# A change to a kernel

A Trainium2 kernel in raw Bass. Each change is traced through the code before it is run; then its result is given, and at the end why.

## The inputs

The reference program's inputs, by name, type and shape:

~~~text
x: float32 [4, 256, 256]
ctx_512: float32 [4, 64, 64]
g_xattn: float32 [4]
g_ffn: float32 [4]
L0_xattn_Wq: float32 [2048, 256]
L0_xattn_w_kc_q: float32 [16, 128, 192]
L0_xattn_w_kc_kv: float32 [16, 128, 64]
L0_xattn_W_qr: float32 [16, 192, 64]
L0_xattn_W_kr: float32 [16, 64, 64]
L0_xattn_Wo: float32 [256, 2048]
L0_ffn_gate_w: float32 [16, 256]
L0_ffn_gate_b: float32 [16]
L0_ffn_w1: float32 [16, 176, 256]
L0_ffn_b1: float32 [16, 176]
L0_ffn_w2: float32 [16, 256, 176]
L0_ffn_b2: float32 [16, 256]
L0_ffn_w3: float32 [16, 176, 256]
L0_ffn_b3: float32 [16, 176]
L0_ffn_ws1: float32 [352, 256]
L0_ffn_bs1: float32 [352]
L0_ffn_ws2: float32 [256, 352]
L0_ffn_bs2: float32 [256]
L0_ffn_ws3: float32 [352, 256]
L0_ffn_bs3: float32 [352]
L1_xattn_Wq: float32 [2048, 256]
L1_xattn_w_kc_q: float32 [16, 128, 192]
L1_xattn_w_kc_kv: float32 [16, 128, 64]
L1_xattn_W_qr: float32 [16, 192, 64]
L1_xattn_W_kr: float32 [16, 64, 64]
L1_xattn_Wo: float32 [256, 2048]
L1_ffn_w1: float32 [1024, 256]
L1_ffn_b1: float32 [1024]
L1_ffn_w2: float32 [256, 1024]
L1_ffn_b2: float32 [256]
L2_xattn_Wq: float32 [256, 256]
L2_xattn_Wkv_expand: float32 [512, 64]
L2_xattn_Wout: float32 [256, 256]
L2_ffn_weight: float32 [256, 256]
L2_ffn_bias: float32 [256]
L3_xattn_Wq: float32 [256, 256]
L3_xattn_Wkv_expand: float32 [512, 64]
L3_xattn_Wout: float32 [256, 256]
L3_ffn_gate_w: float32 [256, 8]
L3_ffn_w_gate_up: float32 [8, 256, 1024]
L3_ffn_w_down: float32 [8, 512, 256]
L3_ffn_shared_gate_up: float32 [256, 1024]
L3_ffn_shared_down: float32 [512, 256]
~~~

## The kernel

This version passes the check below. Parts that the changes do not touch are left out, as marked.

~~~python
from contextlib import ExitStack
import numpy as np
import concourse.bass as bass
from concourse import mybir
P = 128
F32 = mybir.dt.float32
F32R = mybir.dt.float32r
BF16 = mybir.dt.bfloat16
I32 = mybir.dt.int32
ALU = mybir.AluOpType
ACT = mybir.ActivationFunctionType
AX = mybir.AxisListType.X
B, S, D = 4, 256, 256
L, DC = 64, 64
T = B * S // P
# ... lines 16 to 18 left out
NP = H // 2
# ... lines 20 to 51 left out
        self.sem, self.n, self.grow = sem, 0, None
# ... lines 53 to 56 left out
    def wait(self, eng, n=None):
# ... lines 58 to 69 left out
def program(nc, A, out, DR):
    with ExitStack() as top:
        phase = [""]
        def sbuf(ctx, name, shape, dt=F32):
            return ctx.enter_context(nc.sbuf_tensor(phase[0] + name, shape, dt))
        def kept(ctx, name, shape, dt=F32):
# ... lines 76 to 78 left out
        def psum(ctx, name, shape, dt=F32):
            return ctx.enter_context(nc.psum_tensor(phase[0] + name, shape, dt))
        used = []
        def sem(ctx, name):
            used.append(nc.alloc_semaphore(phase[0] + name))
            return used[-1]
# ... lines 85 to 88 left out
        X = sbuf(top, "X", [P, T, D])
        XN = sbuf(top, "XN", [P, T, D])
# ... lines 91 to 96 left out
        MOM = sbuf(top, "MOM", [P, T, 2])
        STD = sbuf(top, "STD", [P, T])
        RSTD = sbuf(top, "RSTD", [P, T])
# ... lines 100 to 105 left out
        def measure(dve, stats, t):
            dve.bn_stats(STATS[:, t, :], X[:, t, :]).then_inc(stats, 1)
            dve.wait_ge(stats, t + 1)
            return dve.bn_aggr(MOM[:, t, :], STATS[:, t, :])
        with ExitStack() as ctx:
# ... lines 111 to 123 left out
            with nc.Block() as block:
                @block.sync
                def _(sp):
                    for dst, src in ((graw, "gates"), (IDENT, "ident"), (kvt, "kvT"), (kvs, "kvT_swapped"), (kcos, "kcos"), (ksin, "ksin")):
                        sp.dma_start(dst[:, :], A[src]).then_inc(loaded, 16)
                    sp.dma_start(X[:, :, :], A["x"].rearrange("(t p) d -> p t d", p=P)).then_inc(x_loaded, 16)
# ... lines 130 to 142 left out
                def _(dve):
# ... lines 144 to 154 left out
                    rope.inc(dve.tensor_tensor(KV[1][:, :], kvt[:, :], KV[0][:, :].bitcast(F32), ALU.subtract))
# ... lines 156 to 163 left out
                    for t in range(T):
                        measure(dve, x_stats, t)
# ... lines 166 to 171 left out
        def early_root(act, measured, rooted):
            act.wait_ge(measured, T // 2)
            act.activation(STD[:, 0:T // 2], MOM[:, 0:T // 2, 1], ACT.Sqrt, bias=EPS[:, 0:1]).then_inc(rooted, 1)
        def early_norm(dve, rooted):
            dve.wait_ge(rooted, 1)
            dve.reciprocal(RSTD[:, 0:T // 2], STD[:, 0:T // 2]).then_inc(rooted, 1)
            dve.wait_ge(rooted, 2)
            for t in range(T // 2):
                dve.tensor_scalar(XN[:, t, :], X[:, t, :], MOM[:, t, 0:1], RSTD[:, t:t + 1], ALU.subtract, ALU.mult)
        def norm(ctx, tag, banks, rooted=0, normalised=0):
            std_ready = sem(ctx, f"{tag}_std_ready")
            stats = Count(sem(ctx, f"{tag}_norm_steps"))
            xn_ready = sem(ctx, f"{tag}_xn_ready")
            xt_turned = sem(ctx, f"{tag}_xt_turned")
            xt_hi = sem(ctx, f"{tag}_xt_hi")
            xt_ready = sem(ctx, f"{tag}_xt_ready")
            def half(j):
                return slice(j // 2 * HALF, j // 2 * HALF + HALF)
            def vector(dve):
                for h in range(normalised, 2):
                    tiles = slice(T // 2 * h, T // 2 * (h + 1))
                    if h >= rooted:
                        dve.wait_ge(std_ready, h + 1 - rooted)
                    stats.inc(dve.reciprocal(RSTD[:, tiles], STD[:, tiles]))
                    stats.wait(dve)
                    for t in range(T // 2 * h, T // 2 * (h + 1)):
                        dve.tensor_scalar(XN[:, t, :], X[:, t, :], MOM[:, t, 0:1], RSTD[:, t:t + 1],
                                          ALU.subtract, ALU.mult).then_inc(xn_ready, 1)
            def vector_low(dve):
                for j in range(4):
                    dve.wait_ge(xt_hi, j + 1)
                    dve.tensor_tensor(xt[1][:, j % 2, half(j)], banks[j], xt[0][:, j % 2, half(j)].bitcast(F32),
                                      ALU.subtract).then_inc(xt_ready, 1)
            def deviation(act):
                for h in range(rooted, 2):
                    tiles = slice(T // 2 * h, T // 2 * (h + 1))
                    act.activation(STD[:, tiles], MOM[:, tiles, 1], ACT.Sqrt, bias=EPS[:, 0:1]).then_inc(std_ready, 1)
            def scalar(act, banks_of=range(4)):
                for j in banks_of:
                    act.wait_ge(xt_turned, j + 1)
                    act.activation(xt[0][:, j % 2, half(j)], banks[j], ACT.Copy).then_inc(xt_hi, 1)
            def tensor(pe):
                for j in range(4):
                    if j // 2 >= normalised:
                        pe.wait_ge(xn_ready, T // 2 * (j // 2 + 1 - normalised))
                    for q in range(T // 2):
                        t = j // 2 * (T // 2) + q
                        last = pe.transpose(banks[j][:, q * P:(q + 1) * P], XN[:, t, (j % 2) * P:(j % 2 + 1) * P], IDENT[:, :])
                    last.then_inc(xt_turned, 1)
            return dict(vector=vector, vector_low=vector_low, deviation=deviation, scalar=scalar, tensor=tensor, ready=xt_ready, xn_ready=xn_ready, xn_count=T - T // 2 * normalised)
        def latent_rope(Y, AT):
            with ExitStack() as ctx:
                W = sbuf(ctx, "W", [P, PAIR_END])
                WS = split(ctx, "WS", [P, PAIR_END])
                G = split(ctx, "G", [P, 2 * CQ])
                C = split(ctx, "C", [P, KD, 2 * CQ])
                U = sbuf(ctx, "U", [P, 3, B, 2 * L])
                COS = sbuf(ctx, "COS", [P, 3, S])
                SIN = sbuf(ctx, "SIN", [P, 3, S])
                RP = sbuf(ctx, "RP", [P, 3, 2, HALF])
                RS = sbuf(ctx, "RS", [P, 2, 2, HALF])
                SM = sbuf(ctx, "SM", [P, 4, H])
                DIFF = XN[:, 0:4, :].rearrange("p t d -> p (t d)")
                PROB = XN[:, 4:8, :].rearrange("p t d -> p (t d)")
                def wide(ap):
                    return ap.rearrange("p (n l) -> p n l", l=L)
                QB = psum(ctx, "QB", [P, 4, 512])
# ... lines 239 to 242 left out
                nrm = norm(ctx, "a0", [QB[:, j, :] for j in range(4)])
                tables = sem(ctx, "tables")
                SECTIONS = (slice(O_WQ, O_KR), slice(O_KR, O_CK), slice(O_CK, PAIR_END))
# ... lines 246 to 278 left out
                with nc.Block() as block:
# ... lines 280 to 292 left out
                    def _(pool):
                        def low(p, c):
                            pool.wait_ge(w_hi[c], p + 1)
                            pool.tensor_tensor(WS[1][:, SECTIONS[c]], W[:, SECTIONS[c]], WS[0][:, SECTIONS[c]].bitcast(F32), ALU.subtract).then_inc(w_lo[c], 1)
# ... lines 297 to 303 left out
                        def normalise(p, age=3):
                            pool.wait_ge(ssum, 2 * p + 2)
                            if age > 2:
                                pool.wait_ge(turned, p)
                            pool.tensor_tensor(wide(PROB), wide(DIFF), SM[:, 2, :].unsqueeze(2).broadcast_to((P, H, L)), ALU.mult).then_inc(normed, 1)
                        for c in range(3):
                            low(0, c)
                        def step(p, age=3, last=False):
                            if age > 1:
                                normalise(p - 2, age)
# ... lines 314 to 322 left out
                        normalise(NP - 2)
                        normalise(NP - 1)
                    @block.scalar
                    def _(act):
# ... lines 327 to 352 left out
                        nrm["deviation"](act)
                        for c in range(3):
                            high(0, c, True)
                        nrm["scalar"](act)
# ... lines 357 to 378 left out
                    def _(dve):
                        nrm["vector"](dve)
                        nrm["vector_low"](dve)
                        def query_weights(p):
                            for h in range(2):
                                dve.wait_ge(c_hi, 2 * p + h + 1)
                                dve.tensor_tensor(mixed(1, h), made(h), mixed(0, h).bitcast(F32), ALU.subtract).then_inc(c_lo, 1)
                        def key_value_weights(p):
                            for k in range(2):
# ... lines 388 to 390 left out
                                dve.tensor_tensor(low, src, high.bitcast(F32), ALU.subtract).then_inc(gy_lo, 1)
# ... lines 392 to 402 left out
                        def mul_rest(p, fresh=False):
# ... lines 404 to 410 left out
                            for a, b in ((slice(0, 64), slice(64, P)), (slice(64, P), slice(0, 64))):
                                dve.tensor_tensor(by_place(RS[a, 0, :, :]), by_place(QB[b, 0:2, :]), SIN[b, 2, :].unsqueeze(1).broadcast_to((64, B, S)), ALU.mult).then_inc(rope_mul, 1)
                        def shift(p, first=False):
# ... lines 414 to 418 left out
                            dve.tensor_tensor(wide(DIFF), wide(SCORES), SM[:, 0, :].unsqueeze(2).broadcast_to((P, H, L)), ALU.subtract).then_inc(shifted, 1)
                        def sums(p):
# ... lines 421 to 423 left out
                            dve.reciprocal(SM[:, 2, :], SM[:, 1, :]).then_inc(ssum, 1)
                        def at_low(p):
                            dve.wait_ge(at_hi, p + 1)
                            dve.tensor_tensor(AT[1][:, bass.ds(p * B * S, B * S)], TURNED, AT[0][:, bass.ds(p * B * S, B * S)].bitcast(F32), ALU.subtract).then_inc(at_lo, 1)
# ... lines 428 to 448 left out
                    def _(pe):
                        nrm["tensor"](pe)
                        pe.wait_ge(nrm["ready"], 4)
# ... lines 452 to 535 left out
        def latent_out(Y, AT, gate):
            with ExitStack() as ctx:
# ... lines 538 to 541 left out
                out_ps, added, stats = sem(ctx, "out_in_psum"), sem(ctx, "added"), sem(ctx, "stats")
                measured, rooted = sem(ctx, "measured"), sem(ctx, "first_roots")
                ROUNDS = NP // 2
                with nc.Block() as block:
                    @block.tensor
                    def _(pe):
                        def values(b):
                            for r in range(ROUNDS):
                                n = b * ROUNDS + r
# ... lines 551 to 558 left out
                        for b in range(B):
                            if b + 1 < B:
                                values(b + 1)
                            pe.wait_ge(z_lo, ROUNDS * (b + 1))
                            for t in range(TB * b, TB * (b + 1)):
                                if t >= 2:
                                    pe.wait_ge(added, t - 1)
                                for pair in range(NP):
                                    at = slice(pair * B * S + t * P, pair * B * S + (t + 1) * P)
# ... lines 568 to 571 left out
                    def _(act):
                        for n in range(B * ROUNDS):
                            b, r = divmod(n, ROUNDS)
# ... lines 575 to 578 left out
                        early_root(act, measured, rooted)
                    @block.vector
                    def _(dve):
                        def low(b):
                            for r in range(ROUNDS):
                                n = b * ROUNDS + r
                                at = slice(2 * r * D, 2 * (r + 1) * D)
                                dve.wait_ge(z_hi, n + 1)
                                dve.tensor_tensor(Z[1][:, b % 2, at], ZP[:, n % 4, :], Z[0][:, b % 2, at].bitcast(F32), ALU.subtract).then_inc(z_lo, 1)
                        low(0)
                        for b in range(B):
                            if b + 1 < B:
                                low(b + 1)
                            for t in range(TB * b, TB * (b + 1)):
                                dve.wait_ge(out_ps, t + 1)
                                dve.scalar_tensor_tensor(out=X[:, t, :], in0=OP[:, t % 2, 0:D], scalar=GATE[:, gate:gate + 1], in1=X[:, t, :],
                                                         op0=ALU.mult, op1=ALU.add).then_inc(added, 1)
                                dve.wait_ge(added, t + 1)
                                measure(dve, stats, t).then_inc(measured, 1)
                                if t == T - 2:
                                    early_norm(dve, rooted)
        def latent_chain(GS, Y, W, WB, SUM, stage_in, scatter, scattered):
            with ExitStack() as ctx:
                AF = sbuf(ctx, "AF", [P, 2, 2, 192])
                KVF = sbuf(ctx, "KVF", [DC, B * L])
                BT = sbuf(ctx, "BT", [P, 2, D])
# ... lines 605 to 611 stand in the diff
                w_in = [[sem(ctx, f"w_in_{c}_{i}") for i in range(2)] for c in range(3)]
                padded, kv_whole = sem(ctx, "a_padded"), sem(ctx, "kv_whole")
                a_ps, a_sb = sem(ctx, "a_in_psum"), sem(ctx, "a_copied")
                kr_ps, kr_sb = sem(ctx, "keys_in_psum"), sem(ctx, "keys_copied")
                bt_ps, bt_sb = sem(ctx, "bt_in_psum"), sem(ctx, "bt_copied")
# ... lines 617 to 623 stand in the diff
                    return GS[i][:, :, :, (4 * g + h) * L:(4 * g + h + 1) * L]
                def g_bank(h):
                    return GB[:, h, :].rearrange("p (k b l) -> p k b l", k=KD, b=B)
                with nc.Block() as block:
                    @block.sync
                    def _(sp):
                        def weights(g):
                            for c, rows, cols in SECTIONS:
                                if g >= 2:
                                    sp.wait_ge((kr_ps, bt_ps, y_ps)[c], g - 1)
                                sp.dma_start(W2[g % 2][0:rows, :, cols], A["L1_pairs"][2 * g:2 * g + 2, 0:rows, cols].rearrange("a p n -> p a n")).then_inc(w_in[c][g % 2], 16)
                        weights(1)
                        weights(2)
                        for i in range(2):
                            sp.wait_ge(sums_done[i], 16 * ((TILES0 + 1 - i) // 2))
                        for half in range(2):
                            tiles = slice(T // 2 * half, T // 2 * (half + 1))
                            for dst, src in ((SUM, "sum_a"), (XN, "sum_b")):
                                sp.dma_start(dst[:, tiles, :], DR[src].rearrange("(t p) d -> p t d", p=P)[:, tiles, :]).then_inc(taken[half], 16)
                        weights(3)
                    @block.gpsimd
                    def _(pool):
                        pool.memset(AF[:, :, :, :].rearrange("p a j n -> p (a j n)"), 0.0).then_inc(padded, 1)
                        pool.tensor_tensor(KVF[:, :], KV[0][0:DC, :].bitcast(F32), KV[1][0:DC, :].bitcast(F32), ALU.add).then_inc(kv_whole, 1)
                        for i in range(scattered, TILES0):
                            scatter(pool, i)
# ... lines 650 to 655 stand in the diff
                            act.wait_ge(kr_ps, g + 1)
                            if g > 0:
                                act.wait_ge(g_ps, 4 * g)
# ... lines 659 to 664 stand in the diff
                        act.wait_ge(measured, T)
                        nrm["deviation"](act)
# ... lines 667 to 692 stand in the diff
                    def _(pe):
                        def step(g):
                            def w(a, c, n, rows=P):
                                return W2[g % 2][0:rows, a, c:c + n]
                            loads = 16 * ((g + 1) // 2)
                            if g == 0:
                                pe.wait_ge(stage_in, 48)
                            else:
                                pe.wait_ge(w_in[0][g % 2], loads)
                            if g > 0:
                                pe.wait_ge(a_sb, g)
                            for a in range(2):
                                for j in range(2):
                                    for q in range(2):
                                        last = pe.matmul(PB[:, 0, (2 * a + j) * R:(2 * a + j + 1) * R], w(a, F_CQ + (2 * j + q) * K, K, ROT), w(a, F_QR + (2 * j + q) * R, R, ROT), start=q == 0, stop=q == 1)
# ... lines 708 to 712 left out
                            for a in range(2):
                                last = pe.matmul(PB[:, 1, a * 256:(a + 1) * 256], w(a, F_KR, 2 * R, DC), KVF[:, :], start=True, stop=True)
# ... lines 715 to 720 left out
                            for a in range(2):
                                for j in range(2):
                                    last = pe.matmul(PB[:, 2, a * D:(a + 1) * D], AF[:, a, :, :].rearrange("p j n -> p (j n)")[:, P * j:P * (j + 1)], w(a, F_WQ + D * j, D), start=j == 0, stop=j == 1)
# ... lines 724 to 726 left out
                            if g > 0:
                                pe.wait_ge(y_lo, g)
                            for a in range(2):
                                for j in range(2):
                                    last = pe.matmul(PB[:, 3, a * D:(a + 1) * D], w(a, F_CK + P * j, P), w(a, F_WO + D * j, D), start=j == 0, stop=j == 1)
                            last.then_inc(y_ps, 1)
                            pe.wait_ge(bt_sb, g + 1)
                            pe.wait_ge(kr_sb, g + 1)
                            for a in range(2):
                                for j in range(2):
                                    h = 2 * a + j
                                    if g > 0:
                                        pe.wait_ge(g_lo, 4 * (g - 1) + h + 1)
                                    for k in range(KD):
                                        last = pe.matmul(GB[:, h, k * 256:(k + 1) * 256], BT[R * j:R * (j + 1), a, k * P:(k + 1) * P], KR[R * j:R * (j + 1), a, :], start=True, stop=True)
# ... lines 742 to 748 stand in the diff
                Z = split(ctx, "Z", [P, 2, NP * D])
                DIFF = XN[:, :, :].rearrange("p t d -> p (t d)").rearrange("p (a n) -> p a n", a=2)
                PROB = sbuf(ctx, "PROB", [P, 2, H * L])
                AT = split(ctx, "ATT", [P, 2, NP * P])
                SM = sbuf(ctx, "SM", [P, 2, 3, H])
                MAGNITUDES = sbuf(ctx, "MAGNITUDES", [P, 1024])
                summed = sem(ctx, f"{tag}_weights_summed")
                SC = psum(ctx, "SC", [P, 2, 512])
                TR = psum(ctx, "TR", [P, 2, 512])
                ZP = psum(ctx, "ZP", [P, 2, 512])
                OP = psum(ctx, "OP", [P, 2, 512])
# ... lines 760 to 763 left out
                out_ps, added = sem(ctx, f"{tag}_out_in_psum"), sem(ctx, f"{tag}_added")
                stats, measured, rooted = (sem(ctx, f"{tag}_{s}") for s in ("stats", "measured", "first_roots"))
                fetched = sem(ctx, f"{tag}_fetched")
                ROUNDS = NP // 2
# ... lines 768 to 773 left out
                with nc.Block() as block:
# ... lines 775 to 779 left out
                    def _(pe):
# ... lines 781 to 791 left out
                        def value(n):
                            b, r = divmod(n, ROUNDS)
# ... lines 794 to 806 left out
                        def mix(t):
                            pe.wait_ge(at_lo, t + 1)
                            pe.wait_ge(z_lo, ROUNDS * (t // TB + 1))
                            if t >= 2:
                                pe.wait_ge(added, t - 1)
# ... lines 812 to 826 left out
                    def _(act):
                        def z_high(n):
                            b, r = divmod(n, ROUNDS)
# ... lines 830 to 850 left out
                        early_root(act, measured, rooted)
# ... lines 852 to 859 left out
                    def _(dve):
                        def z_low(n):
                            b, r = divmod(n, ROUNDS)
                            at = slice(2 * r * D, 2 * (r + 1) * D)
                            dve.wait_ge(z_hi, n + 1)
                            dve.tensor_tensor(Z[1][:, b % 2, at], ZP[:, n % 2, :], Z[0][:, b % 2, at].bitcast(F32), ALU.subtract).then_inc(z_lo, 1)
                        def shift(t):
# ... lines 867 to 872 left out
                            dve.tensor_tensor(wide(DIFF[:, t % 2, :]), src, SM[:, t % 2, 0, :].unsqueeze(2).broadcast_to((P, H, L)), ALU.subtract).then_inc(shifted, 1)
                        def sums(t):
# ... lines 875 to 877 left out
                            dve.reciprocal(SM[:, t % 2, 2, :], SM[:, t % 2, 1, :]).then_inc(ssum, 1)
                        def add(t):
                            dve.wait_ge(out_ps, t + 1)
                            dve.scalar_tensor_tensor(out=X[:, t, :], in0=OP[:, t % 2, 0:D], scalar=GATE[:, gate:gate + 1], in1=X[:, t, :],
                                                     op0=ALU.mult, op1=ALU.add).then_inc(added, 1)
                            dve.wait_ge(added, t + 1)
                            measure(dve, stats, t).then_inc(measured, 1)
                        for i in range(T + 2):
                            if i >= 3:
                                add(i - 3)
                            if i == T + 1:
                                dve.wait_ge(normed, T)
                                early_norm(dve, rooted)
# ... lines 891 to 894 left out
                            if 1 <= i <= T:
                                at = (i - 1) % 2
                                dve.wait_ge(at_hi, i)
                                dve.tensor_tensor(AT[1][:, at, :], flat(TR), AT[0][:, at, :].bitcast(F32), ALU.subtract).then_inc(at_lo, 1)
# ... lines 899 to 901 left out
        def plain_attend(tag, gate, CW, QO, MASKH, CWS, WQ, VB, following=None, next_weights=None, normalised=0):
            with ExitStack() as ctx:
# ... lines 904 to 912 left out
                SC = psum(ctx, "SC", [P, 4, 512])
# ... lines 914 to 916 left out
                nrm = norm(ctx, tag, [SC[:, j, :] for j in range(4)], 1, normalised)
# ... lines 918 to 926 left out
                out_ps, added, stats = (sem(ctx, f"{tag}_{s}") for s in ("out_in_psum", "added", "stats"))
                measured, rooted = sem(ctx, f"{tag}_measured"), sem(ctx, f"{tag}_first_roots")
# ... lines 929 to 940 left out
                def keys_at(b, j):
                    return slice(j * B * L + b * L, j * B * L + (b + 1) * L)
                with nc.Block() as block:
# ... lines 944 to 951 left out
                    def _(pe):
# ... lines 953 to 963 left out
                        nrm["tensor"](pe)
                        for u in range(4):
                            half, j = divmod(u, 2)
                            pe.wait_ge(nrm["ready"], 2 * (half + 1))
# ... lines 968 to 1008 left out
                        def turn_context(t):
                            pe.wait_ge(scaled, t + 1)
                            if t >= 1:
                                pe.wait_ge(added, t)
# ... lines 1013 to 1034 left out
                    def _(act):
                        nrm["deviation"](act)
                        act.wait_ge(kv_ps, 1)
                        act.activation(KH[:, :], TR[:, 0, :], ACT.Copy).then_inc(k_hi, 1)
                        for n in range(2):
                            act.wait_ge(kv_ps, n + 2)
                            for b in (2 * n, 2 * n + 1):
                                for a in range(2):
                                    rows = slice(64 * a, 64 * a + 64)
# ... lines 1044 to 1046 left out
                            nrm["scalar"](act, (2 * n, 2 * n + 1))
# ... lines 1048 to 1051 left out
                        for i in range(STEPS):
# ... lines 1053 to 1064 left out
                            if i == T:
                                early_root(act, measured, rooted)
# ... lines 1067 to 1070 left out
                    def _(pool):
# ... lines 1072 to 1077 left out
                        if following:
# ... lines 1079 to 1082 left out
                            pool.tensor_tensor(CWS[1][:, :], CW[:, :], CWS[0][:, :].bitcast(F32), ALU.subtract).then_inc(w_split, 1)
# ... lines 1084 to 1086 left out
                            pool.tensor_tensor(WQ[1][:, :, :], QO[:, 0:2, :], WQ[0][:, :, :].bitcast(F32), ALU.subtract).then_inc(w_split, 1)
                    @block.vector
                    def _(dve):
                        nrm["vector"](dve)
                        dve.wait_ge(k_hi, 1)
                        dve.tensor_tensor(KL[:, :], TR[:, 0, :], KH[:, :].bitcast(F32), ALU.subtract).then_inc(k_lo, 1)
# ... lines 1093 to 1096 left out
                        nrm["vector_low"](dve)
                        keys(0)
                        for u in range(4):
                            half, j = divmod(u, 2)
                            at = slice(half * HALF, (half + 1) * HALF)
                            dve.wait_ge(q_hi, u + 1)
                            dve.tensor_tensor(QT[1][:, j, at], QBANK[u], QT[0][:, j, at].bitcast(F32), ALU.subtract).then_inc(q_lo, 1)
                        def shift(t):
# ... lines 1105 to 1109 left out
                            dve.tensor_tensor(wide(E[:, t % 4, :]), wide(scores(t)), SM[:, t % 2, 0, :].unsqueeze(2).broadcast_to((P, H, L)), ALU.subtract).then_inc(shifted, 1)
                        def scale(t):
# ... lines 1112 to 1114 left out
                            dve.reciprocal(SM[:, t % 2, 1, :].rearrange("p (q a) -> p q a", a=2), SUMS).then_inc(inverse, 1)
# ... lines 1116 to 1118 left out
                        def add(t):
                            dve.wait_ge(out_ps, t + 1)
                            dve.scalar_tensor_tensor(out=X[:, t, :], in0=OP[:, D:2 * D], scalar=GATE[:, gate:gate + 1], in1=X[:, t, :],
                                                     op0=ALU.mult, op1=ALU.add).then_inc(added, 1)
                            dve.wait_ge(added, t + 1)
                            measure(dve, stats, t).then_inc(measured, 1)
                            if t == T - 2 and following:
                                early_norm(dve, rooted)
# ... lines 1127 to 1135 left out
        def ternary(gate, WT, ASUM, ahead, split_ahead):
            NF = 8
            with ExitStack() as ctx:
# ... lines 1139 to 1147 left out
                NB = psum(ctx, "NB", [P, 4, 512])
                nrm = norm(ctx, "f1", [NB[:, j, :] for j in range(4)], 1, 1)
# ... lines 1150 to 1157 left out
                down_done, added, stats = sem(ctx, "down_done"), sem(ctx, "added"), sem(ctx, "stats")
                measured, rooted = sem(ctx, "measured"), sem(ctx, "first_roots")
# ... lines 1160 to 1163 left out
                with nc.Block() as block:
# ... lines 1165 to 1170 left out
                    def _(pool):
                        pool.wait_ge(b2_ready, 1)
                        pool.wait_ge(nrm["xn_ready"], nrm["xn_count"])
                        pool.tensor_tensor(X[:, :, :], X[:, :, :], B2G[:, :].unsqueeze(1).broadcast_to((P, T, D)), ALU.add).then_inc(b2_added, 1)
                        pool.wait_ge(h_lo, 2 * NF)
                        pool.wait_ge(w_hi, 1)
                        pool.tensor_tensor(CWS[1][:, :], CW[:, :], CWS[0][:, :].bitcast(F32), ALU.subtract)
                        pool.wait_ge(w_hi, 2)
                        pool.tensor_tensor(WQ[1][:, :, :], QO[:, 0:2, :], WQ[0][:, :, :].bitcast(F32), ALU.subtract)
# ... lines 1180 to 1184 left out
                    def _(dve):
# ... lines 1186 to 1192 left out
                        def whole(i):
                            quant.wait(dve)
                            dve.scalar_tensor_tensor(out=WQT[:, i, :], in0=WT[:, i, :], scalar=THR[:, 0, i:i + 1], in1=LE[:, :],
                                                     op0=ALU.is_ge, op1=ALU.subtract).then_inc(wq_ready, 1)
                        low(0)
                        nrm["vector"](dve)
                        dve.wait_ge(b_in, 32)
                        dve.tensor_scalar(B2G[:, :], B2[:, :], GATE[:, gate:gate + 1], None, ALU.mult).then_inc(b2_ready, 1)
                        whole(0)
                        nrm["vector_low"](dve)
                        dve.wait_ge(wq_ready, 1)
                        low(1)
                        whole(1)
                        def parts(n):
                            half, f = CHUNKS[n]
                            at = slice(half * HALF, (half + 1) * HALF)
# ... lines 1209 to 1214 left out
                            dve.tensor_tensor(HS[1][:, f, at], HF[:, n % 2, :], HS[0][:, f, at].bitcast(F32), ALU.subtract).then_inc(h_lo, 1)
                        def add(t):
# ... lines 1217 to 1219 left out
                            dve.scalar_tensor_tensor(out=X[:, t, :], in0=NB[:, t % 4, 0:D], scalar=GATE[:, gate:gate + 1], in1=X[:, t, :],
                                                     op0=ALU.mult, op1=ALU.add).then_inc(added, 1)
                            dve.wait_ge(added, t + 1)
                            measure(dve, stats, t).then_inc(measured, 1)
                            if t == T - 2:
                                early_norm(dve, rooted)
# ... lines 1226 to 1232 left out
                    def _(act):
                        nrm["deviation"](act)
                        nrm["scalar"](act)
# ... lines 1236 to 1247 left out
                        early_root(act, measured, rooted)
                    @block.tensor
                    def _(pe):
                        pe.matmul(UP[:, 0, 0:2], ONES[:, :], ASUM[:, 0:4:2], start=True, stop=False)
                        pe.matmul(UP[:, 0, 0:2], ONES[:, :], ASUM[:, 1:4:2], start=False, stop=True).then_inc(mean_ps, 1)
                        nrm["tensor"](pe)
                        def up(n):
# ... lines 1255 to 1257 left out
                            if f == 0:
                                pe.wait_ge(nrm["ready"], 2 * (half + 1))
# ... lines 1260 to 1266 left out
                        def down(t):
                            if t == 0:
                                pe.wait_ge(wq_ready, 2)
                                pe.wait_ge(nrm["ready"], 4)
                            pe.wait_ge(h_lo, NF * (t // 4 + 1))
                            if t >= 4:
                                pe.wait_ge(added, t - 3)
# ... lines 1274 to 1283 left out
        def rounded(dve, count, dst, tmp, src, inv):
            count.inc(dve.tensor_scalar(tmp, src, inv, MAGIC, ALU.mult, ALU.add))
            count.wait(dve)
            count.inc(dve.tensor_scalar(tmp, tmp, MAGIC, 127.0, ALU.subtract, ALU.min))
            count.wait(dve)
            return dve.tensor_scalar(dst, tmp, -128.0, None, ALU.max)
        def int8_weights(ctx, gate):
# ... lines 1291 to 1305 left out
            def greatest(dve):
# ... lines 1307 to 1313 left out
                wst.inc(dve.reciprocal(WM[:, 3, :], WM[:, 2, :]))
                wst.wait(dve)
            def spread_scales(dve):
                wst.inc(dve.tensor_tensor(WML[:, :], WM[:, 2, :], WMH[:, :].bitcast(F32), ALU.subtract))
# ... lines 1318 to 1327 left out
            return (WQ, IDENTR, WSC, BIG), dict(load=load, step=step)
        def int8(gate, ahead, prepared):
            WQ, IDENTR, WSC, BIG = prepared
            with ExitStack() as ctx:
# ... lines 1332 to 1342 left out
                nrm = norm(ctx, "f2", None, 1, 1)
# ... lines 1344 to 1348 left out
                out_ps, added = sem(ctx, "out_in_psum"), sem(ctx, "added")
                bias_first, bias_added = sem(ctx, "bias_added_first"), sem(ctx, "bias_added")
                ysteps, stats = sem(ctx, "scaled"), sem(ctx, "stats")
                measured, rooted = sem(ctx, "measured"), sem(ctx, "first_roots")
                with nc.Block() as block:
# ... lines 1354 to 1357 left out
                    def _(pool):
                        pool.wait_ge(x_ready, 2)
                        pool.tensor_tensor(X[:, 4:8, :], X[:, 4:8, :], BIG[:, :].unsqueeze(1).broadcast_to((P, 4, D)), ALU.add).then_inc(bias_added, 1)
                        for t in range(T):
# ... lines 1362 to 1366 left out
                            pool.tensor_tensor(X[:, t, :], X[:, t, :], YS[:, t % 4, :], ALU.add).then_inc(added, 1)
                    @block.scalar
                    def _(act):
                        nrm["deviation"](act)
# ... lines 1371 to 1375 left out
                        early_root(act, measured, rooted)
                    @block.vector
                    def _(dve):
                        dve.wait_ge(ws_ps, 1)
                        dve.tensor_scalar(WSB[:, :], SP[:, 0:D], GATE[:, gate:gate + 1], None, ALU.mult).then_inc(scaled_steps, 1)
                        nrm["vector"](dve)
                        for h in range(2):
                            t4 = slice(4 * h, 4 * h + 4)
                            if h == 1:
                                dve.wait_ge(nrm["xn_ready"], 4)
                            xst.inc(dve.tensor_reduce(XM[:, 0, t4], XN[:, t4, :], AX, ALU.max, apply_absolute_value=True))
# ... lines 1387 to 1389 left out
                            xst.inc(dve.reciprocal(XM[:, 2, t4], XM[:, 1, t4]))
                            xst.wait(dve)
                            for t in range(4 * h, 4 * h + 4):
                                xst.inc(dve.tensor_scalar(XR[:, t, :], XN[:, t, :], XM[:, 2, t:t + 1], MAGIC, ALU.mult, ALU.add))
                            xst.wait(dve)
                            xst.inc(dve.tensor_scalar(XR[:, t4, :], XR[:, t4, :], MAGIC, 127.0, ALU.subtract, ALU.min))
                            xst.wait(dve)
                            dve.tensor_scalar(XQ[:, t4, :], XR[:, t4, :], -128.0, None, ALU.max).then_inc(x_ready, 1)
                        dve.tensor_tensor(X[:, 0:4, :], X[:, 0:4, :], BIG[:, :].unsqueeze(1).broadcast_to((P, 4, D)), ALU.add).then_inc(bias_first, 1)
                        for t in range(T):
# ... lines 1400 to 1402 left out
                            if t >= 4:
                                dve.wait_ge(added, t - 3)
                            dve.scalar_tensor_tensor(out=YS[:, t % 4, :], in0=OP[:, t % 4, 0:D], scalar=XM[:, 1, t:t + 1], in1=WSB[:, :],
                                                     op0=ALU.mult, op1=ALU.mult).then_inc(ysteps, 1)
                            if t >= 2:
                                dve.wait_ge(added, t - 1)
                                measure(dve, stats, t - 2).then_inc(measured, 1)
                        for t in (T - 2, T - 1):
                            dve.wait_ge(added, t + 1)
                            measure(dve, stats, t).then_inc(measured, 1)
# ... lines 1413 to 1438 left out
        def routed(gate):
            E, NT, NB, ROW = E3, TILES3, 6, ROW3
            UPW = KD * 2 * HID3
            WIDTH = UPW + HID3 // P * D
            with ExitStack() as ctx:
                W = sbuf(ctx, "W", [P, E + 1, WIDTH])
                XE = sbuf(ctx, "XE", [P, 2, T, ROW])
                XTF = XN[:, :, :].rearrange("p t d -> p (t d)").rearrange("p (k n) -> p k n", k=KD)
# ... lines 1447 to 1481 left out
                std_ready, xn_ready, xt_turned, xt_a, xt_b = (sem(ctx, s) for s in ("std_ready", "xn_ready", "xt_turned", "xt_by_act", "xt_by_dve"))
# ... lines 1483 to 1498 left out
                def half(j):
                    return slice(j // 2 * HALF, j // 2 * HALF + HALF)
                with nc.Block() as block:
                    @block.sync
                    def _(sp):
# ... lines 1504 to 1512 left out
                        for i in range(NT):
# ... lines 1514 to 1516 left out
                            if i == NB - 1:
                                sp.wait_ge(shared_added, T)
                                sp.dma_start(out.rearrange("(t p) d -> p t d", p=P), X[:, :, :]).then_inc(stored, 16)
                        sp.wait_ge(stored, 16)
                    @block.gpsimd
                    def _(pool):
# ... lines 1523 to 1528 left out
                        pool.wait_ge(xn_ready, T)
# ... lines 1530 to 1545 left out
                    def _(act):
                        act.activation(STD[:, T // 2:T], MOM[:, T // 2:T, 1], ACT.Sqrt, bias=EPS[:, 0:1]).then_inc(std_ready, 1)
# ... lines 1548 to 1568 left out
                    def _(dve):
                        for h in range(2):
                            tiles = slice(T // 2 * h, T // 2 * (h + 1))
                            if h == 1:
                                dve.wait_ge(std_ready, 1)
                            steps.inc(dve.reciprocal(RSTD[:, tiles], STD[:, tiles]))
                            steps.wait(dve)
                            for t in range(T // 2 * h, T // 2 * (h + 1)):
                                dve.tensor_scalar(XE[:, 0, t, 0:D], X[:, t, :], MOM[:, t, 0:1], RSTD[:, t:t + 1],
                                                  ALU.subtract, ALU.mult).then_inc(xn_ready, 1)
# ... lines 1579 to 1588 left out
                        dve.tensor_tensor(PR[:, 0, :, :], LOG, row(0), ALU.subtract).then_inc(r_shift, 1)
# ... lines 1590 to 1593 left out
                        did(dve.reciprocal(SM[:, 2, :], SM[:, 1, :]))
# ... lines 1595 to 1608 left out
                        def weigh():
                            did(dve.scalar_tensor_tensor(out=PR[:, 3, :, :], in0=PR[:, 1, :, :], scalar=float(TOP3), in1=PR[:, 2, :, :], op0=ALU.is_lt, op1=ALU.mult))
                            did(dve.tensor_reduce(SM[:, 3, :], PR[:, 3, :, :], AX, ALU.add))
                            did(dve.reciprocal(SM[:, 4, :], SM[:, 3, :]))
# ... lines 1613 to 1618 left out
                        def place():
# ... lines 1620 to 1622 left out
                            did(dve.tensor_scalar(TE[:, 2, :], TE[:, 1, :], MAGIC, None, ALU.subtract))
# ... lines 1624 to 1646 left out
                        def finish(n):
                            dve.wait_ge(down_done, n + 1)
                            src = DN[:, n % 2, 0:D]
                            if n < T:
                                dve.scalar_tensor_tensor(out=X[:, n, :], in0=src, scalar=GATE[:, gate:gate + 1], in1=X[:, n, :], op0=ALU.mult, op1=ALU.add).then_inc(shared_added, 1)
# ... lines 1652 to 1667 left out
                    def _(pe):
                        for j in range(4):
                            pe.wait_ge(xn_ready, T // 2 * (j // 2 + 1))
# ... lines 1671 to 1744 left out
        def routed_many(gate, STAGE, NEXT, MARKED, YB, IDX, stage_in):
            E, NT, NB, NY, HID, ROW = E0, TILES0, 12, 23, HID0, ROW0
# ... lines 1747 to 1760 left out
            def result(i):
                place = i % NY
                if place < 8:
                    return XN[:, place, :]
# ... lines 1765 to 1772 left out
            with ExitStack() as ctx:
# ... lines 1774 to 1779 left out
                GB = sbuf(ctx, "GB", [P, 2, 2 * HID])
# ... lines 1781 to 1818 left out
                std_ready, xn_ready, xt_turned, xt_a, xt_b = (sem(ctx, s) for s in ("std_ready", "xn_ready", "xt_turned", "xt_by_act", "xt_by_dve"))
# ... lines 1820 to 1842 left out
                def half(j):
                    return slice(j // 2 * HALF, j // 2 * HALF + HALF)
# ... lines 1845 to 1855 left out
                with nc.Block() as block:
                    @block.sync
                    def _(sp):
# ... lines 1859 to 1864 left out
                        sp.wait_ge(xn_ready, T // 2)
                        sp.dma_start(DR["rows0"][0:B * S, 0:D].rearrange("(t p) d -> p t d", p=P), XN[:, :, :]).then_inc(rows_out, 16)
# ... lines 1867 to 1873 left out
                        for rows, cols in ((ROT, slice(F_QR, F_WQ)), (P, slice(F_WQ, F_CK)), (P, slice(F_CK, F_END))):
                            sp.dma_start(NEXT[:, :].rearrange("p (a n) -> p a n", a=2)[0:rows, :, cols], A["L1_pairs"][0:2, 0:rows, cols].rearrange("a p n -> p a n")).then_inc(stage_in, 16)
                    @block.gpsimd
                    def _(pool):
# ... lines 1878 to 1886 left out
                        def rest(dst, a, b):
                            bs_split.inc(pool.tensor_tensor(dst, a, b, ALU.subtract))
# ... lines 1889 to 1909 left out
                        added = 0
                        for i in range(NT):
                            if i + AHEAD < NT:
                                gather(i + AHEAD)
                            if added < IN_STAGE:
                                pool.wait_ge(y_ready, added + 1)
                                scatter(pool, added)
                                added += 1
                        for i in range(added, IN_STAGE):
# ... lines 1919 to 1921 left out
                    def _(act):
                        act.activation(STD[:, T // 2:T], MOM[:, T // 2:T, 1], ACT.Sqrt, bias=EPS[:, 0:1]).then_inc(std_ready, 1)
# ... lines 1924 to 1928 left out
                        def silu(n):
# ... lines 1930 to 1936 left out
                            src = GU[:, 0, 0:2 * HID] if kind == "shared" else GB[:, n % 2, 0:HID]
# ... lines 1938 to 1964 left out
                    def _(dve):
                        dve.memset(HP[:, :], 0.0).then_inc(bank_cleared, 1)
                        for h in range(1, 2):
                            tiles = slice(T // 2 * h, T // 2 * (h + 1))
                            dve.wait_ge(std_ready, 1)
                            steps.inc(dve.reciprocal(RSTD[:, tiles], STD[:, tiles]))
                            steps.wait(dve)
                            for t in range(T // 2 * h, T // 2 * (h + 1)):
                                dve.tensor_scalar(XN[:, t, :], X[:, t, :], MOM[:, t, 0:1], RSTD[:, t:t + 1],
                                                  ALU.subtract, ALU.mult).then_inc(xn_ready, 1)
# ... lines 1975 to 1985 left out
                        def probabilities():
# ... lines 1987 to 1989 left out
                            dve.tensor_tensor(PR[:, 0, :, :], LOG, wide(SM[:, 0, :]), ALU.subtract).then_inc(r_shift, 1)
                            dve.wait_ge(r_exp, 1)
                            did(dve.tensor_reduce(SM[:, 1, :], PR[:, 1, :, :], AX, ALU.add))
                            did(dve.reciprocal(SM[:, 2, :], SM[:, 1, :]))
# ... lines 1994 to 2063 left out
                        def add_bias(n, i):
# ... lines 2065 to 2068 left out
                            dve.tensor_tensor(GB[:, n % 2, :], GU[:, n % 2, 0:2 * HID], BIAS[:, bass.ds(e * (2 * HID), 2 * HID)], ALU.add).then_inc(biased, 1)
# ... lines 2070 to 2083 left out
                        def finish(n, t):
                            dve.wait_ge(down_done, n + 1)
                            dve.scalar_tensor_tensor(out=X[:, t, :], in0=DN[:, n % 2, 0:D], scalar=GATE[:, gate:gate + 1], in1=X[:, t, :], op0=ALU.mult, op1=ALU.add).then_inc(shared_added, 1)
# ... lines 2087 to 2109 left out
                    def _(pe):
                        for j in range(4):
                            if j // 2 == 1:
                                pe.wait_ge(xn_ready, T // 2)
# ... lines 2114 to 2407 left out
~~~

## The check

Each version is built for the chip and then run in the instruction-level simulator with its race detector on. The run must end, and the outputs must be finite and agree with the reference within bounds. A version can fail by a data race, a semaphore race, a deadlock, NaN or inf, wrong values, a read of memory that it has not written, or a refusal by the build. The simulator fills memory that was never written with NaN and refuses most reads of bytes that still belong to an earlier tile. The race detector takes semaphore waits and drains, with what follows from them, as order. Queue order serves between TensorE's matmuls and transposes, except in the row-tile case below; on another engine it does not order a compute instruction's write after an earlier compute instruction's read, whatever the distance. It also counts as data races, when nothing orders them, two engines on one PSUM bank and 32-partition quadrant, reads included; two matmuls from different row tiles of one tiling mode into one bank and quadrant; and two Pool instructions in which different Q7 cores both read or both write the same 16 partitions, the cores being counted from each operand's start partition. A wait on an engine's compute instruction covers its earlier compute instructions. Most reads of SBUF or PSUM bytes last written under another tensor's name are refused, padding included.

## Change 1, to the kernel above

~~~diff
--- before.py
+++ after.py
@@ -605,7 +605,7 @@
                 KR = sbuf(ctx, "KR", [P, 2, B * L])
                 PB = psum(ctx, "PB", [P, 4, 512])
                 GB = psum(ctx, "GB", [P, 4, 512])
-                nrm = norm(ctx, "a1", [GB[:, j, :] for j in range(4)])
+                nrm = norm(ctx, "a1", [PB[:, j, :] for j in range(4)], 1, 1)
                 W2 = (W, WB)
                 ROUNDS = NP // 2
                 SECTIONS = ((0, ROT, slice(F_QR, F_WQ)), (1, P, slice(F_WQ, F_CK)), (2, P, slice(F_CK, F_END)))
@@ -617,7 +617,7 @@
                 y_ps, y_hi, y_lo = sem(ctx, "y_in_psum"), sem(ctx, "y_hi"), sem(ctx, "y_lo")
                 g_ps, g_hi, g_lo = sem(ctx, "g_in_psum"), sem(ctx, "g_hi"), sem(ctx, "g_lo")
                 taken = [sem(ctx, f"taken_{i}") for i in range(2)]
-                whole, added, measured, stats = (sem(ctx, s) for s in ("sums_whole", "sums_added", "measured", "stats"))
+                whole, added, measured, stats, rooted = (sem(ctx, s) for s in ("sums_whole", "sums_added", "measured", "stats", "first_roots"))
                 def y_part(g, i):
                     return Y[i][:, g * 2 * D:(g + 1) * 2 * D]
                 def g_part(g, h, i):
@@ -650,6 +650,8 @@
                         for t in range(T):
                             pool.wait_ge(taken[t // (T // 2)], 32)
                             pool.tensor_tensor(XN[:, t, :], SUM[:, t, :], XN[:, t, :], ALU.add).then_inc(whole, 1)
+                            pool.wait_ge(whole, t + 1)
+                            pool.tensor_tensor(X[:, t, :], X[:, t, :], XN[:, t, :], ALU.add).then_inc(added, 1)
                     @block.scalar
                     def _(act):
                         for g in range(ROUNDS):
@@ -659,6 +661,8 @@
                             act.activation(KR[:, :, :].rearrange("p a n -> p (a n)"), PB[:, 1, :], ACT.Copy).then_inc(kr_sb, 1)
                             act.wait_ge(y_ps, g + 1)
                             act.activation(y_part(g, 0), PB[:, 3, :], ACT.Copy).then_inc(y_hi, 1)
+                            if g == ROUNDS - 1:
+                                early_root(act, measured, rooted)
                             for h in range(4):
                                 act.wait_ge(g_ps, 4 * g + h + 1)
                                 act.activation(g_part(g, h, 0), g_bank(h), ACT.Copy).then_inc(g_hi, 1)
@@ -667,26 +671,37 @@
                         nrm["scalar"](act)
                     @block.vector
                     def _(dve):
+                        def gauge(t):
+                            dve.wait_ge(added, t + 1)
+                            measure(dve, stats, t).then_inc(measured, 1)
                         dve.wait_ge(padded, 1)
                         for g in range(ROUNDS):
+                            last = g == ROUNDS - 1
                             dve.wait_ge(a_ps, g + 1)
                             if g > 0:
                                 dve.wait_ge(bt_ps, g)
                             dve.tensor_copy(AF[:, :, :, 0:R], PB[:, 0, 0:4 * R].rearrange("p (a j r) -> p a j r", a=2, j=2)).then_inc(a_sb, 1)
+                            if last:
+                                gauge(4)
                             dve.wait_ge(bt_ps, g + 1)
                             if g > 0:
                                 dve.wait_ge(g_ps, 4 * g)
                             dve.tensor_copy(BT[:, :, :].rearrange("p a n -> p (a n)"), PB[:, 2, :]).then_inc(bt_sb, 1)
+                            if last:
+                                gauge(5)
                             dve.wait_ge(y_hi, g + 1)
                             dve.tensor_tensor(y_part(g, 1), PB[:, 3, :], y_part(g, 0).bitcast(F32), ALU.subtract).then_inc(y_lo, 1)
+                            if last:
+                                gauge(6)
+                                gauge(7)
                             for h in range(4):
                                 dve.wait_ge(g_hi, 4 * g + h + 1)
                                 dve.tensor_tensor(g_part(g, h, 1), g_bank(h), g_part(g, h, 0).bitcast(F32), ALU.subtract).then_inc(g_lo, 1)
-                        for t in range(T):
-                            dve.wait_ge(whole, t + 1)
-                            dve.tensor_tensor(X[:, t, :], X[:, t, :], XN[:, t, :], ALU.add).then_inc(added, 1)
-                            dve.wait_ge(added, t + 1)
-                            measure(dve, stats, t).then_inc(measured, 1)
+                                if g == ROUNDS - 2 and h >= 2:
+                                    gauge(2 * h - 4)
+                                    gauge(2 * h - 3)
+                                if last and h == 1:
+                                    early_norm(dve, rooted)
                         nrm["vector"](dve)
                         nrm["vector_low"](dve)
                     @block.tensor
@@ -742,7 +757,7 @@
                                     last.then_inc(g_ps, 1)
                         for g in range(ROUNDS):
                             step(g)
-                        pe.wait_ge(g_lo, 4 * ROUNDS)
+                        pe.wait_ge(y_lo, ROUNDS)
                         nrm["tensor"](pe)
         def attend(tag, GS, values, gate, scale, causal, ahead, WT, ASUM):
             with ExitStack() as ctx:
~~~

### Trace

1. The diff, in order.
   - `nrm`: the banks move from `GB[:, j, :]` to `PB[:, j, :]`, with `rooted=1, normalised=1`.
   - Semaphores: `rooted` ("first_roots") is added.
   - Pool: after each sum, a wait on `whole` and an add `X[:, t, :] += XN[:, t, :]` that increments `added`.
   - ACT: at `g == ROUNDS - 1`, `early_root` (reads MOM and EPS, writes STD[:, 0:4], increments `rooted`).
   - DVE: `gauge(t)` calls are spread over the last two rounds, `early_norm` is placed after `h == 1` of the last round, and the closing per-tile loop is removed.
   - PE: the wait before `nrm["tensor"]` changes from `g_lo >= 4 * ROUNDS` to `y_lo >= ROUNDS`.

2. Constants. T = 4*256/128 = 8. `PROB = XN[:, 4:8, :]` in `latent_rope` is 1024 wide and is viewed as H by L = 64, so H = 16, NP = 8 and ROUNDS = 4. The last round is g = 3, and `g == ROUNDS - 2` is g = 2.

3. Pool adds. Does the second add read a finished XN tile? For t = 0, Pool waits `taken[0] >= 32`, writes XN[:, 0], increments `whole` to 1, waits `whole >= 1`, then adds into X[:, 0]. At t = 7 the values are `taken[1] >= 32` and `whole >= 8`. Both operands are full-partition SBUF float tiles, which GpSimd may access, and core k keeps its own 16 partitions in both instructions. The `whole` wait closes the read after write.

4. Gauges. In g = 2, h = 2 gives `gauge(0)`, `gauge(1)` and h = 3 gives `gauge(2)`, `gauge(3)`. In g = 3 come 4, 5, 6, 7. The order is 0 to 7, so `stats >= t + 1` inside `measure` counts correctly, and each gauge waits `added >= t + 1` from the Pool add that wrote X[:, t]. `bn_aggr` increments `measured` to t + 1. The removed loop's waits on `whole` and `added` are replaced by the Pool wait and the gauge wait.

5. Can the gauges form a cycle? DVE in g = 2 waits for `added`, so for Pool, so for `taken`, so for the SP loads of SUM and XN. SP reaches those after `weights(2)`, whose waits ask for `kr_ps`, `bt_ps`, `y_ps` >= 1, all from g = 0, and after `sums_done` from the scatters, which Pool issues before its sums. `weights(3)` comes after these loads and waits for counts of 2, from g = 1. PE in g = 3 needs those weights; DVE's gauges in g = 2 do not need g = 3. ACT's `early_root` waits `measured >= 4`, supplied at the end of DVE's g = 2 round; ACT has by then issued the g = 2 `g_hi` copies that DVE needs. No cycle appears in the printed lines.

6. `early_norm` inputs. DVE waits `rooted >= 1`, which ACT increments after `measured >= 4`; this orders MOM and STD for tiles 0 to 3. The reciprocal raises `rooted` to 2, DVE waits for it, and four `tensor_scalar` instructions write XN[:, 0] to XN[:, 3]. Those overwrite sums that Pool read in its X adds; the gauge waits `added >= 4` and later ones cover those reads. These four writes carry no `then_inc`.

7. Second half of the norm. `deviation` runs only h = 1, after `measured >= 8`. `vector` runs h = 1, waits `std_ready >= 1`, and increments `xn_ready` four times, on XN[:, 4] to XN[:, 7]. For j = 2 and j = 3 the PE condition `j // 2 >= normalised` is 1 >= 1, and the wait is `xn_ready >= 4 * (1 + 1 - 1) = 4`. That closes tiles 4 to 7.

8. Bank reuse. Are the transposes into PB banks 0 to 3 clear of the last readers? Bank 0 is read by DVE's AF copy, bank 2 by its BT copy and bank 3 by DVE's subtract, all at or before the instruction that makes `y_lo` 4. ACT's read of bank 3 precedes `y_hi`, which DVE waited for. ACT's read of bank 1 ends with `kr_sb`, and PE waits `kr_sb >= g + 1` in the same step. `y_lo >= 4` is therefore enough for the PB banks, and the GB banks still being evacuated are different banks. The bank question closes.

9. First half of the PE transposes. What orders the read of XN[:, 0:4] after `early_norm`? For j = 0 and j = 1, `j // 2 >= normalised` is 0 >= 1, false, so there is no `xn_ready` wait. The transpose `pe.transpose(banks[j][...], XN[:, t, ...], IDENT)` for t = 0 to 3 depends only on what PE waited for earlier. Those waits on DVE and ACT are:
   - `y_lo >= 4`, incremented on DVE in g = 3 before `gauge(6)`, `gauge(7)`, the h loop and `early_norm`;
   - within `step(3)`, at most `g_lo >= 4 * 2 + 3 + 1 = 12`, incremented at the end of DVE's g = 2 round;
   - `a_sb`, `bt_sb`, `kr_sb`, all earlier than `early_norm`.

   DVE reaches `early_norm` only after the subtract for g = 3, h = 1, which makes `g_lo` 14. No PE wait before j = 0 asks for 13 or more, and none asks for `rooted`.

10. Could an indirect path order them? PE's own g = 3 matmuls raise `g_ps`, ACT copies and raises `g_hi`, and DVE follows: this leads from PE to DVE, the wrong way. The later `xn_ready >= 4` wait does cover `early_norm`, since a wait on an engine's compute instruction covers its earlier compute ones, but it stands at j = 2, after the reads of j = 0 and 1. Other `norm(..., 1, 1)` users, such as `ternary` with "f1", do not run `early_norm` for that norm in the same block; the preceding function runs it. The architecture page of the Trainium skill says engines run in parallel and synchronize only through semaphores, so nothing else helps. The removed `g_lo >= 16` wait would have covered at most the h loop, including `early_norm`, which precedes h = 2's subtract.

11. Effect. PE can transpose tiles 0 to 3 while they still hold the sums, so values would also be wrong on such a schedule. The bytes are written and finite there: Pool's XN tiles 0 to 3 are ordered by `added` through the gauges before `y_lo` 4. So neither NaN nor an unwritten read comes first.

12. Weighing. Steps 3 to 8 close. Step 9 leaves DVE's writes of XN[:, 0:4] and PE's reads of the same bytes unordered on every schedule; wrong values are the consequence where PE runs early. The race detector takes waits as order and finds none here, so the forecast is a data race.

Verdict before the run: it fails with a data race (chance of passing: 3 in 100).

### Result

The version failed with a data race.

~~~text
RaceCondition: Single-core race (core 0)
WRITE(XN) without proper synchronization with prior op READ(XN) which is PE instruction #1967, but this WRITE is only synchronized with PE instructions through #1962.
Prior Instruction I-9653 :  PE Matmult wait:S[chain1_y_lo]>=4 out=[dt.float32@chain1_PB_set:[[2048, 128], [1, 128]]] in=[dt.float32@IDENT_set:[[128, 128], [1, 128]], dt.float32@XN_set:[[2048, 128], [1, 128]]] start_tensor_calc=True stop_tensor_calc=True is_transpose=True tile_size=(128, 128) tile_position=(0, 0) 
Current Instruction I-9476 : DVE TensorScalarPtr wait:S[chain1_first_roots]>=2 out=[dt.float32@XN_set:[[2048, 128], [1, 256]]] in=[dt.float32@X_set:[[2048, 128], [1, 256]], dt.float32@MOM_set:[[16, 128], [1, 1]], dt.float32@RSTD_set:[[8, 128], [1, 1]]] op0=AluOpType.subtract reverse0=False op1=AluOpType.mult reverse1=False apply_transpose=False is_tensor_scalar_addr=False is_scalar_tensor_tensor=False is_tensor_tensor_scan=False negate_second_output=False 
~~~

## Trying a fix

Step 9 found it. I-9653, PE instruction #1967, is the first transpose reading XN, behind only chain1_y_lo >= 4; I-9476 is an early_norm write behind first_roots >= 2, synchronized only through PE #1962. PE needs g_lo >= 15: the h = 2 subtract follows early_norm on DVE.

~~~diff
--- before.py
+++ after.py
@@ -758,5 +758,5 @@
                         for g in range(ROUNDS):
                             step(g)
-                        pe.wait_ge(y_lo, ROUNDS)
+                        pe.wait_ge(g_lo, 4 * ROUNDS - 1)
                         nrm["tensor"](pe)
         def attend(tag, GS, values, gate, scale, causal, ahead, WT, ASUM):
~~~

The subtract that raises g_lo to 15 stands after early_norm, so the wait covers its four XN writes and also the earlier y_lo increments that free the PB banks. It needs only g_ps 15, which PE raises before waiting, so no cycle arises. The sixteenth increment follows the counted ones on DVE. The remaining risk is a second fault in the moved adds or in left-out lines that the race hid. Chance of passing: 90 in 100.

The patched version passed the check.

The pass confirms that the new wait covers `early_norm`; the patched version was not run on a chip. The patch cures the fault and orders slightly more than needed: the transposes also wait for the h = 2 subtract, so that overlap is given up. An increment on the last `early_norm` write, with PE waiting for it, would avoid it. "It needs only g_ps 15" is false: the DVE increment also waits for `rooted`, and through it for `measured` and `added`.

## Why change 1 failed

The deciding rule, from the check and the Trainium skill's architecture page, is that engines are ordered only through semaphores. Before the change `normalised` was 0, so `tensor` waited `xn_ready` >= 4 before j = 0, and the `g_lo` wait stood in front of it. A chip would be harmed too: in the order the simulator took, PE transposes sums instead of normalised rows. No chip was run.

The trace in hindsight. The forecast was right, and by the real cause. Steps 9 and 10 decided it, and both hold.

The patched version keeps the gauges, the Pool adds and the PB banks, so its pass bears out steps 3, 4 and 5 for this check. Step 8 is not tested alone, because the wait for `g_lo` 15 comes after `y_lo` 4 on DVE and covers it too. Step 5 rested partly on scatter lines left out, and the remark in step 10 about other `norm` users on lines partly left out. The wrong values of step 11 were not reached by the run.

To carry over. When half of a producer moves to a helper whose writes increment no semaphore and a flag drops the consumer's wait, check that some other wait by the consumer can be met only after the helper's writes, not merely after an earlier instruction on the same engine.
